# A change to a kernel

A Trainium2 kernel in raw Bass. Each change is traced through the code before it is run; then its result is given, and at the end why.

## The inputs

The reference program's inputs, by name, type and shape:

~~~text
L0_attn_x: float32 [8, 512, 128]
L0_attn_W_rvk: float32 [384, 128]
L0_attn_W_out: float32 [128, 128]
L0_attn_time_decay: float32 [128]
L0_attn_time_first: float32 [128]
L0_ffn_Win: float32 [128, 64]
L0_ffn_bin_: float32 [64]
L0_ffn_W1: float32 [64, 16]
L0_ffn_b1: float32 [64, 16]
L0_ffn_W2: float32 [64, 16]
L0_ffn_b2: float32 [64]
L0_ffn_Wout: float32 [64, 128]
L0_ffn_bout: float32 [128]
L0_c: float32 [8, 128]
L0_wmod: float32 [128, 768]
L1_attn_W_Q: float32 [128, 128]
L1_attn_W_K: float32 [128, 128]
L1_attn_W_V: float32 [128, 128]
L1_attn_W_O: float32 [128, 128]
L1_ffn_w_g: float32 [8, 128]
L1_ffn_c_fc: float32 [8, 128, 512]
L1_ffn_c_proj: float32 [8, 512, 128]
L1_c: float32 [8, 128]
L1_wmod: float32 [128, 768]
L2_attn_W_in: float32 [128, 128]
L2_attn_b_in: float32 [128]
L2_attn_W_qkva: float32 [2048, 128]
L2_attn_b_qkva: float32 [2048]
L2_attn_W_y: float32 [128, 512]
L2_attn_b_y: float32 [128]
L2_attn_W_out: float32 [128, 128]
L2_attn_b_out: float32 [128]
L2_attn_h0_re: float32 [8, 32, 32]
L2_attn_h0_im: float32 [8, 32, 32]
L2_ffn_gate_w: float32 [2, 128]
L2_ffn_w1: float32 [2, 128, 512]
L2_ffn_b1: float32 [2, 512]
L2_ffn_w2: float32 [2, 512, 128]
L2_ffn_b2: float32 [2, 128]
L2_ffn_sw1: float32 [128, 512]
L2_ffn_sb1: float32 [512]
L2_ffn_sw2: float32 [512, 128]
L2_ffn_sb2: float32 [128]
L2_c: float32 [8, 128]
L2_wmod: float32 [128, 768]
L3_attn_Wq: float32 [128, 1024]
L3_attn_Wk: float32 [128, 1024]
L3_attn_Wv: float32 [128, 256]
L3_attn_Wa: float32 [128, 8]
L3_attn_Wb: float32 [128, 8]
L3_attn_Wg: float32 [128, 256]
L3_attn_Wo: float32 [256, 128]
L3_attn_A_log: float32 [8]
L3_attn_dt_bias: float32 [8]
L3_attn_conv_q: float32 [1024, 4]
L3_attn_conv_k: float32 [1024, 4]
L3_attn_conv_v: float32 [256, 4]
L3_attn_o_norm_w: float32 [32]
L3_ffn_W_r: float32 [128, 128]
L3_ffn_W_k: float32 [128, 128]
L3_ffn_W_v: float32 [128, 128]
L3_ffn_mu_r: float32 [128]
L3_ffn_mu_k: float32 [128]
L3_c: float32 [8, 128]
L3_wmod: float32 [128, 768]
~~~

## The kernel

This version passes the check below. Parts that the changes do not touch are left out, as marked.

~~~python
from contextlib import ExitStack
import numpy as np
import concourse.bass as bass
from concourse import mybir
F32 = mybir.dt.float32
U32 = mybir.dt.uint32
ALU = mybir.AluOpType
ACT = mybir.ActivationFunctionType
AX = mybir.AxisListType
C = 128
B = 8
T = 512
# ... lines 13 to 17 left out
class Steps:
    def __init__(self, steps, stage, counts, unit=1):
        self.steps, self.stage, self.counts, self.unit, self.n = steps, stage, counts, unit, 0
    def did(self, name=None):
        self.n += self.unit
        if name is not None:
            self.counts[self.stage, self.steps.name, name] = self.n
        return self.unit
    def at(self, name):
        return self.counts.get((self.stage, self.steps.name, name), 1)
class Kernel:
    def __init__(self, nc, counts):
        self.nc, self.counts, self.stack, self.w = nc, counts, ExitStack(), {}
# ... lines 31 to 33 left out
    def sb(self, name, shape, dt=F32, stack=None):
        return (stack or self.stack).enter_context(self.nc.sbuf_tensor(name, shape, dt))
# ... lines 36 to 44 left out
class Norm:
    def __init__(self, k, st, tag, bank_c, bank_v, x, h, mod, shift, scale, tmp):
        self.k, self.st, self.tag, self.x, self.h, self.tmp = k, st, tag, x, h, tmp
        self.pc, self.pv = k.ps[:, bank_c, :], k.ps[:, bank_v, :]
        self.shift, self.scale = mod[:, shift:shift + 1], mod[:, scale:scale + 1]
# ... lines 50 to 55 left out
    def scalar(self, e):
# ... lines 57 to 63 left out
        e.activation(self.tmp[:, 2, :], self.tmp[:, 1, :], ACT.Exp, scale=-0.5).then_inc(act.steps, act.did(g + "rs"))
    def vector(self, e):
        pe, act, dve, pool, _ = self.st
        g = self.tag
        e.wait_ge(act.steps, act.at(g + "rs"))
        e.tensor_tensor(self.tmp[:, 1, :], self.pc, self.tmp[:, 2, :], ALU.mult).then_inc(dve.steps, dve.did())
        e.wait_ge(dve.steps, dve.n)
        e.tensor_scalar(self.h, self.tmp[:, 1, :], self.scale, self.shift, ALU.mult, ALU.add).then_inc(dve.steps, dve.did(g + "h"))
def ts(i, n):
    return slice(i * n, (i + 1) * n)
GROUPS = {
    "all": ["center", "mean", "ident"],
    "modulation": ["cT", "wmod"],
    "layers01": ["W_rvk", "W_out0", "decay", "time_first", "Win0", "bin_0", "W1_0", "b1_0", "W2_0", "b2_0", "Wout0",
# ... lines 78 to 84 stand in the diff
def place(k, a, names, stack):
    for name in names:
        k.w[name] = k.sb("w_" + name, list(a[name].shape), a[name].dtype, stack)
def load(k, a, group, stack):
    place(k, a, GROUPS[group], stack)
    pe, act, dve, pool, dma = k.stage("load_" + group)
    with k.nc.Block() as block:
        @block.sync
        def _(e):
            for name in GROUPS[group]:
                e.dma_start(k.w[name][:], a[name]).then_inc(dma.steps, dma.did("all"))
            e.wait_ge(dma.steps, dma.at("all"))
    k.end()
def load_weights(k, a):
    nc = k.nc
    place(k, a, GROUPS["all"], k.stack)
# ... lines 101 to 106 left out
    place(k, a, GROUPS["modulation"], scope)
    cT = k.sb("c_silu", [C, 4, B], stack=scope)
    with scope, nc.Block() as block:
# ... lines 110 to 117 left out
        def _(e):
            e.wait_ge(dma.steps, dma.at("all"))
            e.activation(cT[:], k.w["cT"][:], ACT.Exp, scale=-1.0).then_inc(act.steps, act.did("exp"))
# ... lines 121 to 182 left out
def layer0(k, q1, k1, v1, qbar, kbar):
    nc = k.nc
    with ExitStack() as s:
# ... lines 186 to 195 left out
        for pair in range(B // 2):
# ... lines 197 to 199 left out
            na, nb, nq = ([Norm(k, st, f"{tag}{l}", 4 * l, 4 * l + 1, xb[l][:], h[l][:], mod[l], shift, scale, tmp[l]) for l in range(2)]
                          for tag, mod, shift, scale in (("a", m0, SA, CA), ("b", m0, SB_, CB), ("q", m1, SA, CA)))
            with nc.Block() as block:
# ... lines 203 to 251 left out
                def _(e):
# ... lines 253 to 255 left out
                    for l in range(2):
                        e.wait_ge(pe.steps, pe.at(f"k{l}"))
                        e.activation(ks[l][:], bank(l, 2), ACT.Copy).then_inc(act.steps, act.did(f"k{l}"))
                        e.wait_ge(dve.steps, dve.at(f"er{l}"))
                        e.activation(er[l][:], er[l][:], ACT.Exp, scale=-1.0).then_inc(act.steps, act.did())
# ... lines 261 to 269 left out
                    for l in range(2):
# ... lines 271 to 273 left out
                        e.activation(d1[l][:], d1[l][:], ACT.Exp, scale=-1.0).then_inc(act.steps, act.did(f"inv{l}"))
                    for l in range(2):
                        nb[l].scalar(e)
                    for l in range(2):
# ... lines 278 to 280 left out
                        for j in range(8):
                            if l:
                                e.wait_ge(pe.steps, pe.at(f"read{j}" if j < 7 else "mlp0"))
                            e.activation(hid[:, j, :], er[l][:], ACT.Relu, bias=k.w["b1_0"][:, j:j + 1],
                                                  scale=k.w["W1_0"][:, j:j + 1]).then_inc(act.steps, act.did(f"hid{j}_{l}"))
# ... lines 286 to 290 left out
                    for l in range(2):
                        for i, dst in ((0, q1), (1, k1)):
                            e.wait_ge(pe.steps, pe.at(f"p{i}_{l}"))
                            e.activation(dst[:, batch(l), :].rearrange("p a t -> p (a t)"), bank(l, (2, 3, 0)[i]), ACT.Copy).then_inc(act.steps, act.did(f"cp{i}_{l}"))
# ... lines 295 to 382 left out
def block_attention(k, q1, k1, v1, idx_row):
# ... lines 384 to 386 left out
    with ExitStack() as s:
# ... lines 388 to 399 left out
        for group in range(T // 32 // BLOCKS):
            pe, act, dve, pool, dma = k.stage("attention")
            block_at = lambda q: group * BLOCKS + q
            with nc.Block() as block:
# ... lines 404 to 471 left out
                def _(e):
# ... lines 473 to 478 left out
                    for n in range(UNITS):
                        for r in range(4):
                            e.wait_ge(pe.steps, pe.at(f"pt{n}{r}"))
                            e.activation(pt[:, n % 2, ts(r, 4), :].rearrange("p a c -> p (a c)"),
                                         k.ps[0:NK, BANK_PT + r % 2, :], ACT.Copy).then_inc(act.steps, act.did(f"pt{n}{r}"))
# ... lines 484 to 530 left out
def attention_out(k, o1, h1, lg):
    nc = k.nc
    LANES = 4
    with ExitStack() as s:
# ... lines 535 to 537 left out
        for four in range(B // LANES):
# ... lines 539 to 542 left out
            with nc.Block() as block:
# ... lines 544 to 564 left out
                def _(e):
                    e.preload_act_table_set(EXP_LN)
                    for l in range(LANES):
                        n[l].scalar(e)
                        e.activation(flat(k.X[:, batch(l), :]), xb[l][:], ACT.Copy).then_inc(act.steps, act.did())
# ... lines 570 to 584 left out
def route(k, lg, gate_rows):
# ... lines 586 to 588 left out
    with ExitStack() as s:
# ... lines 590 to 600 left out
        rows = k.sb("rt_rows", [C, 2, C], stack=s)
        wide = lambda ap: ap.unsqueeze(2).to_broadcast([C, NT, E])
        pe, act, dve, pool, dma = k.stage("route")
        with nc.Block() as block:
            @block.vector
            def _(e):
# ... lines 607 to 643 left out
                e.wait_ge(pe.steps, pe.at("rows"))
                e.tensor_copy(rows[:].rearrange("p a t -> p (a t)"), k.ps[:, 2, 0:2 * C]).then_inc(dve.steps, dve.did("rows"))
            @block.scalar
            def _(e):
# ... lines 648 to 653 left out
                e.activation(pr[:, 0], lse[:], ACT.Exp, scale=-0.5).then_inc(act.steps, act.did())
                e.wait_ge(dve.steps, dve.at("log_second"))
                e.activation(pr[:, 1], pr[:, 1], ACT.Exp, scale=0.5).then_inc(act.steps, act.did("roots"))
            @block.tensor
            def _(e):
# ... lines 659 to 665 left out
                ins.then_inc(pe.steps, pe.did("rows"))
            @block.sync
            def _(e):
                e.wait_ge(dve.steps, dve.at("rows"))
                for i in range(2):
                    e.dma_start(gate_rows[ts(i, 4), :].rearrange("x (n t) -> (x n) t", t=C), rows[:, i, :]).then_inc(dma.steps, dma.did("rows"))
                e.wait_ge(dma.steps, dma.at("rows"))
# ... lines 673 to 750 left out
class Silu:
# ... lines 752 to 762 left out
    def scalar(self, e):
# ... lines 764 to 766 left out
        e.activation(a, a, ACT.Exp, scale=-1.0).then_inc(act.steps, act.did())
# ... lines 768 to 770 left out
        e.activation(a, a, ACT.Exp, scale=-1.0).then_inc(act.steps, act.did(g + "i"))
# ... lines 772 to 774 left out
def gla(k):
    nc = k.nc
    with ExitStack() as s:
        sb = lambda name, shape: k.sb("g_" + name, shape, stack=s)
# ... lines 779 to 798 left out
        H0, Hs = sb("H0", [C, 2, 96]), sb("H", [C, 16, 96])
        S, S2 = sb("S", [C, 2, 4, 2, 32]), sb("S2", [C, 256])
        y = sb("y", [C, 2, 2, T])
        P = [k.ps[:, i, :] for i in range(8)]
# ... lines 803 to 806 left out
        H = lambda n, g: H0[:, g] if n == 0 else Hs[:, n - 1]
# ... lines 808 to 819 left out
        ORDER = (("copy", 0), ("keys", 0), ("scores", 0), ("turn", "decays"), ("turn", "values"), ("gains", 0), ("scores", 1), ("make", "center"),
                 ("sums", 0), ("states", 0), ("gains", 1), ("make", "spread"), ("outputs", 0), ("turn", "run0"), ("make", "normed"), ("scores", 2),
                 ("sums", 1), ("states", 1), ("make", "hidden"), ("gains", 2), ("outputs", 1), ("turn", "run1"), ("make", "gate"), ("sums", 2),
                 ("states", 2), ("make", "gated"), ("turn", "blocks"), ("make", "project"), ("scores", 3), ("turn", "carry"), ("gains", 3),
                 ("outputs", 2), ("make", "units"), ("turn", "turned"), ("sums", 3), ("states", 3), ("out", "hidden"), ("outputs", 3),
                 ("out", "gate"), ("turn", "split"), ("out", "gated"), ("out", "last"))
        PRODUCTS = [(j, ri) for j in (2, 0, 1) for ri in range(2)]
        def stage(name, copy_g, sg, tg, mb, mg, ob):
            st = pe, act, dve, pool, dma = k.stage(name)
            has = {"copy": copy_g is not None, "turn": tg is not None, "make": mg is not None, "out": ob is not None}
            def in_turn(**does):
                for what, which in ORDER:
                    if has.get(what, sg is not None) and what in does:
                        if what != "make" or mg == 0 or which in ("project", "units"):
                            does[what](which)
            with nc.Block() as block:
                @block.gpsimd
                def _(e):
# ... lines 838 to 849 left out
                    def turn(what):
# ... lines 851 to 859 left out
                    in_turn(make=make, turn=turn)
                @block.tensor
                def _(e):
# ... lines 863 to 887 left out
                    def gains(i):
# ... lines 889 to 891 left out
                        for j in range(4):
# ... lines 893 to 895 left out
                            rows = ts(j, 32)
                            for part, h4 in ((part, h4) for part in range(2) for h4 in range(4)):
                                ins = e.matmul(P[2 * odd + 1][ts(h4, 32), 256 + j * 64:320 + j * 64], KT[rows, (KR, KI)[part], i, ts(h4, 32)],
                                               V[rows, i, 4 * sg + h4, (slice(32, 96), slice(0, 64))[part]], start=(part == 0), stop=(part == 1),
                                               tile_position=(32 * j, 32 * h4))
                        ins.then_inc(pe.steps, pe.did(f"g{i}"))
                    def outputs(i):
# ... lines 903 to 908 left out
                        for turn_ in range(4):
                            for part, second, bank in ((part, second, bank) for part in range(2) for second in range(2) for bank in range(2)):
                                j, h4 = (turn_ + bank) % 4, 2 * bank + second
                                rows, t = ts(j, 32), slice(i * C + 32 * j, i * C + 32 * j + 32)
                                ins = e.matmul(P[4 + bank][ts(second, 64), t], V[rows, i, 4 * sg + h4, (slice(32, 96), slice(0, 64))[part]],
                                               S[rows, i % 2, h4, part, :], start=(turn_ == 0 and part == 0), stop=False,
# ... lines 915 to 917 left out
                        for j, part, h4 in ((j, part, h4) for j in range(4) for part in range(2) for h4 in (0, 2, 1, 3)):
                            t = slice(i * C + 32 * j, i * C + 32 * j + 32)
                            ins = e.matmul(P[4 + h4 // 2][ts(h4 % 2, 64), t], H(4 * i + j, sg)[ts(h4, 32), (slice(32, 96), slice(0, 64))[part]],
# ... lines 921 to 923 left out
                    def turn(what):
# ... lines 925 to 968 left out
                    in_turn(keys=keys, scores=scores, gains=gains, outputs=outputs, turn=turn, make=make, out=out)
                @block.scalar
                def _(e):
                    def copy(_):
                        for pair in range(2):
                            e.activation(y[:, copy_g, pair], P[4 + pair], ACT.Copy).then_inc(act.steps, act.did(f"copy{pair}"))
                    def keys(_):
                        for r in range(2):
                            e.wait_ge(pe.steps, pe.at(f"kt{r}"))
                            e.activation(KT[:, r], P[6 + r].rearrange("p (i x) -> p i x", i=4), ACT.Copy).then_inc(act.steps, act.did(f"kt{r}"))
                    def inverse_of_one_plus_exp(a):
                        e.activation(a, a, ACT.Exp, scale=-1.0).then_inc(act.steps, act.did())
# ... lines 981 to 983 left out
                    def make(what):
# ... lines 985 to 987 left out
                        elif what == "spread":
# ... lines 989 to 991 left out
                            e.activation(tmp[:, 2, :], tmp[:, 1, :], ACT.Exp, scale=-0.5).then_inc(act.steps, act.did("normed"))
                        elif what == "gate":
# ... lines 994 to 996 left out
                            e.activation(a, a, ACT.Exp, scale=-1.0).then_inc(act.steps, act.did("z"))
# ... lines 998 to 1006 left out
                        elif what == "units":
# ... lines 1008 to 1013 left out
                            e.activation(rs[:], E3[:, mg], ACT.Exp, scale=-0.5).then_inc(act.steps, act.did("rs"))
                    def turn(what):
                        if what == "decays":
                            e.wait_ge(dve.steps, dve.at("unit"))
                            e.activation(unit[:, 0], unit[:, I], ACT.Copy, scale=-1.0).then_inc(act.steps, act.did("unit"))
                            e.wait_ge(dve.steps, dve.at("d0"))
                            e.activation(E[0][:], F[0][:], ACT.Exp, scale=-1.0).then_inc(act.steps, act.did())
# ... lines 1021 to 1029 left out
                        elif what == "values":
                            e.wait_ge(dve.steps, dve.at("v1"))
                            e.activation(V[:, :, ts(tg, 4), 0:32], V[:, :, ts(tg, 4), 64:96], ACT.Copy, scale=-1.0).then_inc(act.steps, act.did())
                        elif what == "carry":
                            e.wait_ge(dve.steps, dve.at("U"))
                            e.activation(U[:, 0], U[:, 2], ACT.Copy, scale=-1.0).then_inc(act.steps, act.did("U"))
                        elif what == "split":
                            for i in range(3):
                                e.wait_ge(dve.steps, dve.at(f"Q{i}"))
                                e.activation(Q[i][:, 0], Q[i][:, 2], ACT.Copy, scale=-1.0).then_inc(act.steps, act.did())
                    def out(what):
                        if what == "gate":
                            e.wait_ge(dve.steps, dve.at("yz"))
                            inverse_of_one_plus_exp(gate2[:])
                            e.activation(gate2[:], gate2[:], ACT.Exp, scale=-1.0).then_inc(act.steps, act.did("yz"))
# ... lines 1045 to 1048 left out
                    in_turn(copy=copy, keys=keys, make=make, turn=turn, out=out)
                @block.vector
                def _(e):
# ... lines 1052 to 1067 left out
                    def states(i):
                        e.wait_ge(pe.steps, pe.at(f"g{i}"))
                        for j in range(4):
                            c_ = 4 * i + j
                            new, end = H(c_ + 1, sg), 32 * c_ + 31
                            e.scalar_tensor_tensor(new[:, 32:96], H(c_, sg)[:, 32:96], F3[:, sg, end:end + 1],
# ... lines 1074 to 1097 left out
                    def turn(what):
# ... lines 1099 to 1121 left out
                        elif what in ("run0", "run1"):
# ... lines 1123 to 1130 left out
                            for x in (range(1, 8) if what == "run0" else range(8, 16)):
# ... lines 1132 to 1135 left out
                                e.tensor_tensor(cb[:, :, :, x], A1, A2, ALU.add).then_inc(dve.steps, dve.did("run"))
# ... lines 1137 to 1203 left out
                    in_turn(sums=sums, states=states, make=make, turn=turn, out=out)
# ... lines 1205 to 1226 left out
def routed_mlp(k):
    nc = k.nc
    with ExitStack() as s:
# ... lines 1230 to 1235 left out
        P = [k.ps[:, i, :] for i in range(8)]
# ... lines 1237 to 1242 left out
        with nc.Block() as block:
# ... lines 1244 to 1280 left out
            def _(e):
# ... lines 1282 to 1286 left out
                def roots(b):
# ... lines 1288 to 1290 left out
                    e.activation(tmp[b % 2][:, 2, :], tmp[b % 2][:, 1, :], ACT.Exp, scale=-0.5).then_inc(act.steps, act.did(f"rs{b}"))
# ... lines 1292 to 1294 left out
                for i, (b, p_, f) in enumerate(order):
# ... lines 1296 to 1299 left out
                    if b + 1 < B and NEXT.get(i % 12) == "center":
                        squares(b + 1)
                    elif b + 1 < B and NEXT.get(i % 12) == "mean":
# ... lines 1303 to 1330 left out
                e.wait_ge(dve.steps, dve.at("gate"))
                norm(0)
                masks(0)
                for b in range(1, B):
                    norm(b)
                    if b >= 2:
                        out(b - 2)
                    masks(b)
                out(B - 2)
                out(B - 1)
        k.end()
def delta_rule(k):
# ... lines 1343 to 1349 stand in the diff
        hp_of = lambda u: hp2[:, u // 2 % 2]
        QK = k.sb("d_QK", [C, 2, 12, T], stack=s)
        KT = k.sb("d_KT", [C, NT - 1, NH, C], stack=s)
        VG = k.sb("d_values_gates", [C, 2, NT, 256], stack=s)
        V, G = VG[:, 0], VG[:, 1]
        O = k.sb("d_O", [C, NT, NH, 32], stack=s)
        OT = k.sb("d_OT", [C, 2, T], stack=s)
        sq = k.sb("d_sq", [C, 4, T], stack=s)
        small = {n: k.sb("d_" + n, [C, NT, NH], stack=s) for n in
# ... lines 1359 to 1364 stand in the diff
        M = k.sb("d_M", [C, 4, 5, 4, 32], stack=s)
        A32, Y = (k.sb("d_" + n, [C, 4, 4, 32], stack=s) for n in ("A32", "Y"))
        F, X, W = (k.sb("d_" + n, [C, 2, 4, 32], stack=s) for n in ("F", "X", "W"))
        rv, zz, ze, o1 = (k.sb("d_" + n, [C, 2, 4, 32], stack=s) for n in ("r", "zz", "ze", "o1"))
        P = [k.ps[:, i, :] for i in range(8)]
        q = small
        pe, act, dve, pool, dma = k.stage("delta_start")
        w_plain = QK[:].rearrange("p c h t -> p (c h t)")[:, 20 * T:].rearrange("p (c f) -> p c f", c=2)
        with nc.Block() as block:
            @block.sync
            def _(e):
                e.dma_start(w_plain, k.dram["Wqk3"]).then_inc(dma.steps, dma.did("plain"))
                e.wait_ge(dma.steps, dma.at("plain"))
            @block.scalar
            def _(e):
                e.activation(neg_a[:], k.w["A_log"][:], ACT.Exp).then_inc(act.steps, act.did("a"))
            @block.vector
            def _(e):
                e.memset(hp2[:, :, 0:3], 0.0).then_inc(dve.steps, dve.did())
                for j in range(TAPS):
                    e.tensor_tensor(w_v[:, j], k.w["Wv3"][:], k.w["conv_v"][:, j], ALU.mult).then_inc(dve.steps, dve.did())
                e.wait_ge(act.steps, act.at("a"))
# ... lines 1387 to 1393 stand in the diff
                def _(e):
                    src = k.dram["conv_qk"][n].rearrange("(a j) f -> a j f", a=1)
# ... lines 1396 to 1404 stand in the diff
        inv, mk, few = v4(P[0][:, 0:128]), P[1], P[3]
        bank = lambda i: P[2]
        squares = lambda x: sq[:, x % 4]
        INVERT = [("x", 0)] + [(step, l) for l in range(1, 4) for step in "fx"] + [("f", 4), ("y", 4)]
        SOLVE = [("state", 0), ("solve", 0)] + [(step, j) for j in range(1, 4) for step in ("before", "solve")] + [("finish", 0)]
        MAKE = {0: 0, 3: 1, 6: 2}
        NI = len(INVERT)
        NU, TU = 2 * B, NT * NI
        def pieces_at():
            at = {}
            def put(u, turn, *piece, place=2):
                at.setdefault((TU * u + turn, place), []).append((u,) + piece)
            for turn in range(-6 * NI, NU * TU, NI):
                put(0, turn - 1, "table", 0)
            for u in range(NU):
                if u % 2 == 0:
                    for turn, x in ((-55, 1), (-54, 2), (-52, 3)):
                        put(u, turn, "norm", x)
                for turn, piece in ((-36, ("small", 0)), (-35, ("gate", 0)), (-33, ("gate", 1)), (-30, ("gate", 2)), (-27, ("gate", 3)), (-27, ("gate", 4))):
                    put(u, turn, *piece)
                for x in range(5):
# ... lines 1426 to 1432 stand in the diff
                for x in range(NT):
                    put(u, NI * x - 14, "values", x)
                    put(u, NI * x - 13, "values_done", x)
                    put(u, NI * x - 3, "scale", x)
                put(u, 16, "weigh", 0)
                for x in range(NT - 1):
                    put(u, NI * x - 11, "keys", x)
                    put(u, NI * x - 10, "keys_done", x)
                for turn, x in ((9, 0), (10, 1), (11, 2)):
                    put(u, TU + turn, "rms", x)
                if u % 2:
                    for turn, x in ((12, 0), (14, 1), (16, 2)):
                        put(u, TU + turn, "out", x)
            return at
        def all_units(name):
# ... lines 1448 to 1451 left out
            def in_turn(make, invert, solve, prepare):
                first, last = min(at)[0], max(at)[0]
                for turn in range(first, max(last, NU * TU + len(SOLVE)) + 1):
                    u, i, step = turn // TU, turn % TU // NI, turn % NI
                    for piece in at.get((turn, 0), ()):
                        prepare(*piece)
                    if turn >= 0 and step < len(SOLVE) and 0 < turn // NI <= NU * NT:
                        n = turn // NI - 1
                        solve(n // NT, n % NT, *SOLVE[step])
                    n = turn // NI + 1
                    if step in MAKE and 0 <= n < NU * NT:
                        make(n // NT, n % NT, MAKE[step])
                    for piece in at.get((turn, 1), ()):
                        prepare(*piece)
                    if 0 <= turn < NU * TU:
                        invert(u, i, *INVERT[step])
                    for piece in at.get((turn, 2), ()):
# ... lines 1469 to 1476 left out
            tap_bank = lambda run: P[4 + run % 2]
            def emptied(e, u, what, x):
# ... lines 1479 to 1482 left out
                on_dve = {("norm", 1): "nh", ("small", 0): "abread", ("gate", 2): "gc", ("out", 2): "x"}
# ... lines 1484 to 1488 left out
            with nc.Block() as block:
                @block.tensor
                def _(e):
                    def make(u, c, part):
                        n, g, t = chunk(u, c), u % 2, ts(c, C)
                        if part == 0:
# ... lines 1495 to 1498 left out
                            for h in range(4):
                                ins = e.matmul(mk[:, ts(h, C)], q["g"][:, c, 4 * g + h:4 * g + h + 1].to_broadcast([C, C]), k.w["upto3"][:], start=True, stop=True)
                            ins.then_inc(pe.steps, pe.did(f"gb{n}"))
                        else:
# ... lines 1503 to 1505 left out
                            for h in range(4):
                                H = 4 * (u % 3) + h
                                ins = e.matmul(mk[:, ts(h, C)], QK[:, 1, H, t], QK[:, part - 1, H, t], start=True, stop=True)
                            ins.then_inc(pe.steps, pe.did((f"kq{n}", f"kk{n}")[part - 1]))
                    def products(stationary, moving):
                        for h in range(4):
                            for j in range(4):
                                rows = ts(j, 32)
                                ins = e.matmul(inv[rows, h], stationary[rows, h], moving[rows, h], start=True, stop=True, tile_position=(32 * j, 32 * j))
# ... lines 1515 to 1531 left out
                    def solve(u, c, step, j):
                        n, g = chunk(u, c), u % 2
                        rows, a, y = ts(j, 32), (2 * c + g) % 6, (2 * c + g) % 4
                        b = bank(c)
                        if step == "state":
                            if u or c:
                                e.wait_ge(dve.steps, dve.at("out" + (chunk(u, c - 1) if c else chunk(u - 1, 3))))
                            if c:
                                e.wait_ge(dve.steps, dve.at(f"S{chunk(u, c - 1)}"))
                                for half, what in ((0, 1), (1, 0)):
                                    for h in range(4):
                                        ins = e.matmul(b[:, half * 128 + 32 * h:half * 128 + 32 * h + 32], QK[:, what, 4 * (u % 3) + h, ts(c, C)], S[:, 4 * g + h], start=True, stop=True)
                                ins.then_inc(pe.steps, pe.did(f"s{n}"))
                        elif step == "before":
                            e.wait_ge(dve.steps, dve.at(f"w{j - 1}{n}"))
                            for h in range(4):
                                ins = e.matmul(b[rows, ts(h, 32)], A[:, a, h, rows], W[:, g, h], start=True, stop=True, tile_position=(0, 32 * j))
                            ins.then_inc(pe.steps, pe.did(f"b{j}{n}"))
                        elif step == "solve":
# ... lines 1551 to 1553 left out
                            for h in range(4):
                                ins = e.matmul(b[rows, 256 + 32 * h:288 + 32 * h], Y[rows, y, h], rv[rows, g, h], start=True, stop=True,
# ... lines 1556 to 1566 left out
                    def prepare(u, what, x):
# ... lines 1568 to 1575 left out
                        elif what == "small":
                            emptied(e, u, "small", 0)
                            e.wait_ge(dve.steps, dve.at(f"u{u - g}nh"))
                            b = ring_bank(u, "small", 0)
                            for i in range(NT):
                                ins = e.matmul(b[:, ts(i, 16)], hp_of(u)[:, 3 + i * C:3 + i * C + C], k.w["Wab3"][:], start=True, stop=True)
                            ins.then_inc(pe.steps, pe.did(tag + "ab"))
                        elif what == "values":
                            emptied(e, u, "values", x)
                            cols, b = ts(g, 128), ring_bank(u, "values", x)
                            for j in range(TAPS):
                                e.matmul(b[:, 0:128], hp_of(u)[:, j + x * C:j + x * C + C], w_v[:, j, cols], start=(j == 0), stop=(j == TAPS - 1))
                            e.matmul(b[:, 128:256], hp_of(u)[:, 3 + x * C:3 + x * C + C], k.w["Wg3"][:, cols], start=True,
                                     stop=True).then_inc(pe.steps, pe.did(f"{tag}values{x}"))
# ... lines 1590 to 1600 stand in the diff
                            e.wait_ge(pool.steps, pool.at(f"{tag}sq{x}"))
                            if x == 0 and u:
                                e.wait_ge(dve.steps, dve.at(f"u{u - 1}ssq"))
                            row = 4 * (x % 2) + x // 2
                            e.matmul(few[0:8, :], k.w["picks"][:, row, :], squares(x), start=(x == 0), stop=(x == 7)).then_inc(pe.steps, pe.did(f"{tag}ss{x}"))
                        elif what == "norms" and x == 1:
                            e.wait_ge(dve.steps, dve.at(tag + "rows"))
                            for i in range(NT):
                                ins = e.matmul(few[:, ts(i, 8)], sq_rows[:, ts(i, C)], k.w["ident"][0:8, 0:8], start=True, stop=True)
                            ins.then_inc(pe.steps, pe.did(tag + "ssq"))
                        elif what == "gate" and x == 2:
                            hs = ts(g, 4)
# ... lines 1613 to 1615 left out
                            e.matmul(b[:, 0:16], k.w["upto3"][:], q["g"][:, :, hs], start=True, stop=True)
                            e.matmul(b[:, 16:32], k.w["ones3"][:], q["g"][:, :, hs], start=True, stop=True).then_inc(pe.steps, pe.did(tag + "cum"))
                        elif what == "keys":
# ... lines 1619 to 1621 left out
                            for h in range(4):
                                ins = e.transpose(b[:, ts(h, C)], QK[:, 1, 4 * (u % 3) + h, ts(x, C)], k.w["ident"][:])
                            ins.then_inc(pe.steps, pe.did(f"{tag}keys{x}"))
                        elif what == "out":
# ... lines 1626 to 1632 left out
                            else:
                                e.wait_ge(act.steps, act.at(f"{tag}oT1"))
                                for half in range(2):
                                    ins = e.matmul(b, k.w["Wo3"][:, half, :], OT[:, half], start=(half == 0), stop=(half == 1))
# ... lines 1637 to 1639 left out
                def _(e):
                    def make(u, c, part):
                        n, g = chunk(u, c), u % 2
                        a = (2 * c + g) % 4
                        if part == 0:
                            e.wait_ge(act.steps, act.at(f"d{n}"))
                            e.tensor_tensor(D[:, g], D[:, g], k.w["upto3"][:].unsqueeze(1).to_broadcast([C, 4, C]), ALU.mult).then_inc(pool.steps, pool.did(f"d{n}"))
                        elif part == 2:
                            e.wait_ge(act.steps, act.at(f"a{n}"))
                            for l, levels in enumerate((slice(0, 1), slice(1, 5))):
                                many = levels.stop - levels.start
                                e.tensor_tensor(M[:, a, levels], A32[:, a].unsqueeze(1).to_broadcast([C, many, 4, 32]),
                                                k.w["joins"][:, levels].unsqueeze(2).to_broadcast([C, many, 4, 32]), ALU.mult).then_inc(pool.steps, pool.did(f"c{l}{n}"))
                    def prepare(u, what, x):
                        tag, g = f"u{u}", u % 2
                        if what == "weigh":
# ... lines 1656 to 1658 left out
                            e.tensor_tensor(gate, gate, k.w["o_norm_w"][:].unsqueeze(1).unsqueeze(1).to_broadcast([C, NT, 4, 32]), ALU.mult).then_inc(pool.steps, pool.did(tag + "weighted"))
                        elif what == "taps_done":
# ... lines 1661 to 1664 left out
                            e.wait_ge(act.steps, act.at(f"{tag}run{x}"))
                            qk = QK[:, x % 2, 4 * (u % 3) + x // 2]
# ... lines 1667 to 1669 left out
                def _(e):
                    def make(u, c, part):
# ... lines 1672 to 1675 left out
                        elif part == 2:
                            e.wait_ge(dve.steps, dve.at(f"A{n}"))
                            for j in range(4):
                                e.activation(A32[ts(j, 32), (2 * c + g) % 4], A[ts(j, 32), (2 * c + g) % 6, :, ts(j, 32)], ACT.Copy).then_inc(act.steps, act.did(f"a{n}"))
                    def invert(u, c, step, l):
                        n, g = chunk(u, c), u % 2
                        if step == "f":
                            e.wait_ge(pe.steps, pe.at(f"f{l}{n}"))
                            e.activation(F[:, g], inv, ACT.Copy).then_inc(act.steps, act.did(f"f{l}{n}"))
                    def prepare(u, what, x):
                        tag, g = f"u{u}", u % 2
                        hs = ts(g, 4)
                        four = lambda n: q[n][:, :, hs]
                        if what == "norm" and x == 1:
                            e.wait_ge(pe.steps, pe.at(tag + "nc"))
                            e.activation(tmp[:, 0, :], ring_bank(u, "norm", 1), ACT.Square).then_inc(act.steps, act.did(tag + "nsq"))
                        elif what == "norm" and x == 2:
                            e.wait_ge(pe.steps, pe.at(tag + "nv"))
                            e.activation(tmp[:, 1, :], ring_bank(u, "norm", 2), ACT.Ln, bias=k.eps[:, 0:1]).then_inc(act.steps, act.did(tag + "nln"))
                            e.wait_ge(act.steps, act.at(tag + "nln"))
                            e.activation(tmp[:, 1, :], tmp[:, 1, :], ACT.Exp, scale=-0.5).then_inc(act.steps, act.did(tag + "nrs"))
                        elif what == "table":
                            e.preload_act_table_set(EXP_LN)
                        elif what == "values_done":
# ... lines 1700 to 1708 stand in the diff
                            e.activation(four("t"), four("t"), ACT.Exp).then_inc(act.steps, act.did())
                            e.wait_ge(act.steps, act.n)
                            e.activation(four("beta"), four("beta"), ACT.Ln, bias=1.0).then_inc(act.steps, act.did())
                            e.activation(four("sp"), four("t"), ACT.Ln, bias=1.0).then_inc(act.steps, act.did(tag + "sp"))
                            e.wait_ge(act.steps, act.n)
                            e.activation(four("beta"), four("beta"), ACT.Exp, scale=-1.0).then_inc(act.steps, act.did(tag + "beta"))
                        elif what == "gate" and x == 4:
                            e.wait_ge(dve.steps, dve.at(tag + "gc"))
                            e.activation(four("ga"), four("gc"), ACT.Exp).then_inc(act.steps, act.did())
                            e.activation(four("end"), four("end"), ACT.Exp).then_inc(act.steps, act.did())
                            e.activation(four("gtot"), four("gtot"), ACT.Exp).then_inc(act.steps, act.did(tag + "ga"))
                        elif what == "norms" and x == 3:
# ... lines 1721 to 1723 left out
                            e.activation(four("qn"), ssq[:, 0, :, hs], ACT.Exp, scale=-0.5).then_inc(act.steps, act.did())
                            e.activation(four("n2"), ssq[:, 1, :, hs], ACT.Exp, scale=-1.0).then_inc(act.steps, act.did())
                            e.activation(four("kn"), ssq[:, 1, :, hs], ACT.Exp, scale=0.5).then_inc(act.steps, act.did(tag + "norms"))
                        elif what == "keys_done":
                            e.wait_ge(pe.steps, pe.at(f"{tag}keys{x}"))
                            e.activation(KT[:, x, hs].rearrange("p h x -> p (h x)"), ring_bank(u, "keys", x), ACT.Copy).then_inc(act.steps, act.did(f"{tag}keys{x}"))
                        elif what == "rms" and x == 1:
# ... lines 1731 to 1734 left out
                            e.activation(ms, ms, ACT.Exp, scale=-0.5).then_inc(act.steps, act.did(tag + "rms"))
                        elif what == "out" and x < 2:
                            e.wait_ge(pe.steps, pe.at(f"{tag}oT{x}"))
                            e.activation(OT[:, x], ring_bank(u, "out", x), ACT.Copy).then_inc(act.steps, act.did(f"{tag}oT{x}"))
# ... lines 1739 to 1741 left out
                def _(e):
                    wide = lambda name_, c, g, w: q[name_][:, c, 4 * g:4 * g + 4].unsqueeze(2).to_broadcast([C, 4, w])
                    eye32 = k.w["eye32"][:].unsqueeze(1).to_broadcast([C, 4, 32])
# ... lines 1745 to 1766 left out
                    def invert(u, c, step, l):
                        n, g = chunk(u, c), u % 2
                        y = (2 * c + g) % 4
                        if l == 0:
                            e.wait_ge(pool.steps, pool.at(f"c0{n}"))
                            e.tensor_tensor(Y[:, y], eye32, M[:, y, 0], ALU.subtract).then_inc(dve.steps, dve.did(f"y0{n}"))
# ... lines 1773 to 1782 left out
                    def solve(u, c, step, j):
                        n, g = chunk(u, c), u % 2
                        rows, b, s_g = ts(j, 32), bank(c), S[:, ts(g, 4)]
                        if step == "state":
                            e.memset(W[:, g], 0.0).then_inc(dve.steps, dve.did())
                            v = v4(V[:, c, ts(g, 128)])
                            e.wait_ge(dve.steps, dve.at(f"u{u}scale{c}"))
# ... lines 1790 to 1800 left out
                        elif step == "before":
                            e.wait_ge(pe.steps, pe.at(f"b{j}{n}"))
                            e.tensor_tensor(rv[rows, g], rv[rows, g], v4(b[:, 0:128])[rows], ALU.subtract).then_inc(dve.steps, dve.did(f"r{j}{n}"))
                        elif step == "solve":
                            e.wait_ge(pe.steps, pe.at(f"w{j}{n}"))
                            e.tensor_copy(W[rows, g], v4(b[rows, 256:384])).then_inc(dve.steps, dve.did(f"w{j}{n}"))
# ... lines 1807 to 1820 left out
                            else:
                                if c < NT - 1:
                                    e.tensor_tensor(s_g, s_g, new, ALU.add).then_inc(dve.steps, dve.did(f"S{n}"))
                                e.tensor_tensor(o1[:, g], o1[:, g], res, ALU.add).then_inc(dve.steps, dve.did())
                                e.wait_ge(dve.steps, dve.n)
                                e.tensor_tensor(O[:, c, ts(g, 4)], o1[:, g], wide("qn", c, g, 32), ALU.mult).then_inc(dve.steps, dve.did(f"out{n}"))
                    def prepare(u, what, x):
                        tag, g = f"u{u}", u % 2
                        hs = ts(g, 4)
                        four = lambda n: q[n][:, :, hs]
                        if what == "norm" and x == 3:
                            b = u // 2
                            e.wait_ge(act.steps, act.at(tag + "nrs"))
# ... lines 1834 to 1839 stand in the diff
                                e.wait_ge(act.steps, act.at(tag + "norms"))
                            vals = v4(V[:, x, ts(g, 128)])
                            e.tensor_tensor(vals, vals, wide("kn", x, g, 32), ALU.mult).then_inc(dve.steps, dve.did(f"{tag}scale{x}"))
                        elif what == "gate" and x == 0:
                            e.wait_ge(pe.steps, pe.at(tag + "ab"))
                            ab = ring_bank(u, "small", 0)[:, 0:64].rearrange("p (i x) -> p i x", i=NT)
                            e.tensor_tensor(four("z"), ab[:, :, hs], k.w["dt_bias"][:, hs].unsqueeze(1).to_broadcast([C, NT, 4]), ALU.add).then_inc(dve.steps, dve.did())
                            e.tensor_scalar(four("beta"), ab[:, :, 8 + 4 * g:12 + 4 * g], LEAST, None, ALU.max).then_inc(dve.steps, dve.did(tag + "abread"))
                            e.wait_ge(dve.steps, dve.n)
                            e.tensor_scalar(four("t"), four("z"), -1.0, None, ALU.mult).then_inc(dve.steps, dve.did())
                            e.wait_ge(dve.steps, dve.n)
                            e.tensor_tensor(four("t"), four("t"), four("z"), ALU.min).then_inc(dve.steps, dve.did(tag + "negabs"))
# ... lines 1852 to 1865 left out
                        elif what == "norms" and x == 0:
                            e.wait_ge(pe.steps, pe.at(tag + "ss7"))
                            e.tensor_copy(sq_rows[:], few[0:8, :]).then_inc(dve.steps, dve.did(tag + "rows"))
# ... lines 1869 to 1902 left out
def channel_mix(k):
    nc = k.nc
    with ExitStack() as s:
# ... lines 1906 to 1908 left out
        P = [k.ps[:, i, :] for i in range(8)]
# ... lines 1910 to 1913 left out
        with nc.Block() as block:
# ... lines 1915 to 1950 left out
            def _(e):
# ... lines 1952 to 1961 left out
                def roots(b):
# ... lines 1963 to 1965 left out
                    e.activation(tmp[b % 2][:, 2, :], tmp[b % 2][:, 1, :], ACT.Exp, scale=-0.5).then_inc(act.steps, act.did(f"rs{b}"))
                def sigmoid(b):
                    v = rr[b % 2][:]
                    e.wait_ge(dve.steps, dve.at(f"r{b}"))
                    e.activation(v, v, ACT.Exp, scale=-1.0).then_inc(act.steps, act.did())
# ... lines 1971 to 1973 left out
                    e.activation(v, v, ACT.Exp, scale=-1.0).then_inc(act.steps, act.did(f"r{b}"))
# ... lines 1975 to 2021 left out
def build(nc, a, counts, upto=99, first=0):
    k = Kernel(nc, counts)
    k.dram = a
    with k.stack:
# ... lines 2026 to 2054 left out
        if first <= 5 <= upto:
            with ExitStack() as s:
                load(k, a, "delta", s)
# ... lines 2058 to 2068 left out
def layouts(i):
# ... lines 2070 to 2083 left out
    halves = lambda v: c(v.reshape(64, 8, 2).transpose(2, 0, 1).reshape(128, 8))
# ... lines 2085 to 2101 left out
    o["c_proj"] = c(i["L1_ffn_c_proj"].reshape(8, 4, C, C).transpose(2, 0, 1, 3))
    o["W_in2"] = c(i["L2_attn_W_in"].T)
    o["b_in2"] = c(i["L2_attn_b_in"][:, None])
    wq = i["L2_attn_W_qkva"].reshape(2, 4, 32, 4, 2, C)
    bq = i["L2_attn_b_qkva"].reshape(2, 4, 32, 4, 2)
    sel = [0, 1, 3]
    o["W_qka"] = c(wq[:, :, :, sel].transpose(5, 3, 4, 0, 1, 2).reshape(C, 3, 2, 2, C))
    o["b_qka"] = c(bq[:, :, :, sel].transpose(1, 2, 3, 4, 0).reshape(C, 3, 2, 2))
    o["W_v2"] = c(wq[:, :, :, 2].transpose(4, 0, 1, 3, 2).reshape(C, 512))
    o["b_v2"] = c(np.broadcast_to(bq[:, :, :, 2].transpose(0, 1, 3, 2).reshape(1, 512), (C, 512)))
    o["W_y2"] = c(i["L2_attn_W_y"].reshape(C, 4, 2, 32, 2).transpose(2, 4, 3, 1, 0).reshape(C, 4, C))
    o["b_y2"] = c(i["L2_attn_b_y"][:, None])
    o["W_out2"] = c(i["L2_attn_W_out"].T)
    o["b_out2"] = c(i["L2_attn_b_out"][:, None])
    h0 = np.stack([i["L2_attn_h0_re"], i["L2_attn_h0_im"]], 2)
    o["h0"] = c(h0.reshape(2, 4, 32, 64).transpose(1, 2, 0, 3).reshape(C, 2, 64))
    s_, t_ = np.arange(C)[:, None] % 32, np.arange(32)[None]
    same8 = (s_ // 8 == t_ // 8) & (s_ <= t_)
    half8 = (s_ // 16 == t_ // 16) & (s_ // 8 < t_ // 8)
    o["gla_mask"] = c(np.stack([same8, half8], 1).astype(np.float32))
    o["gate_w2"] = c(i["L2_ffn_gate_w"].T)
    o["w1_2"] = c(np.stack([*i["L2_ffn_w1"], i["L2_ffn_sw1"]], 1))
    o["w2_2"] = c(np.stack([*i["L2_ffn_w2"], i["L2_ffn_sw2"]], 0).reshape(3, 4, C, C).transpose(2, 0, 1, 3))
    o["b1_2"] = c(np.stack([*i["L2_ffn_b1"], i["L2_ffn_sb1"]], 0).reshape(3, 4, C).transpose(2, 0, 1))
# ... lines 2126 to 2131 stand in the diff
    o["Wg3"] = c(i["L3_attn_Wg"])
    o["Wab3"] = c(np.concatenate([i["L3_attn_Wa"], i["L3_attn_Wb"]], 1))
    o["Wo3"] = c(i["L3_attn_Wo"].reshape(2, C, C).transpose(1, 0, 2))
    for n in ("A_log", "dt_bias", "o_norm_w"):
        o[n] = rows(i["L3_attn_" + n])
    s_, t_ = np.arange(C)[:, None], np.arange(C)[None]
    joins = np.stack([(s_ // (2 * n) == t_ // (2 * n)) & (s_ // n < t_ // n) for n in (1, 2, 4, 8, 16)], 1)
    o["joins"] = np.tile(joins[0:32, :, 0:32].astype(np.float32), (4, 1, 1))
    o["eye32"] = np.tile(np.eye(32, dtype=np.float32), (4, 1))
    o["upto3"], o["ones3"] = o["upto"].copy(), o["ones"].copy()
    o["picks"] = rows(np.eye(8, dtype=np.float32))
    for n in "rkv":
# ... lines 2144 to 2160 left out
~~~

## The check

Each version is built for the chip and then run in the instruction-level simulator with its race detector on. The run must end, and the outputs must be finite and agree with the reference within bounds. A version can fail by a data race, a semaphore race, a deadlock, NaN or inf, wrong values, a read of memory that it has not written, or a refusal by the build. The simulator fills memory that was never written with NaN and refuses most reads of bytes that still belong to an earlier tile.

## Change 1, to the kernel above

~~~diff
--- before.py
+++ after.py
@@ -78,7 +78,7 @@
                  "bout_0", "W_Q", "W_K", "W_V", "W_O", "head_mask", "head_scale", "w_gate1", "rev8", "upto", "ones",
                  "c_fc", "c_proj"],
     "gla": ["W_in2", "b_in2", "W_qka", "b_qka", "W_v2", "b_v2", "W_y2", "b_y2", "W_out2", "b_out2", "h0", "gla_mask"],
-    "delta": ["Wv3", "Wg3", "Wab3", "Wo3", "A_log", "dt_bias", "conv_v", "o_norm_w", "joins", "eye32", "upto3", "ones3", "picks"],
+    "delta": ["conv_q", "Wv3", "Wg3", "Wab3", "Wo3", "A_log", "dt_bias", "conv_v", "o_norm_w", "joins", "eye32", "upto3", "ones3", "picks"],
     "mix": ["W_r3", "W_k3", "W_v3", "mu"],
     "mlp2": ["gate_w2", "w1_2", "w2_2", "b1_2", "b2_2"],
 }
@@ -1343,7 +1343,7 @@
     nc = k.nc
     TAPS, NH, NT = 4, 8, 4
     with ExitStack() as s:
-        w_qk = k.sb("d_w_qk", [C, TAPS, 2, 8 * C], stack=s)
+        w_q, w_k = k.sb("d_w_q", [C, 8 * C], stack=s), k.sb("d_w_k", [C, TAPS, 8 * C], stack=s)
         w_v = k.sb("d_w_v", [C, TAPS, 256], stack=s)
         neg_a = k.sb("d_neg_a", [C, NH], stack=s)
         hp2 = k.sb("d_hp", [C, 2, T + 3], stack=s)
@@ -1359,6 +1359,7 @@
                  ("beta", "z", "g", "t", "gc", "gam", "end", "ga", "qn", "kn", "gtot", "n2", "sp", "ms")}
         ssq = k.sb("d_ssq", [C, 2, NT, NH], stack=s)
         sq_rows = k.sb("d_square_rows", [8, T], stack=s)
+        cv = k.sb("d_conv", [C, T], stack=s)[:]
         S = k.sb("d_S", [C, NH, 32], stack=s)
         D = k.sb("d_D", [C, 2, 4, C], stack=s)
         A, Pm = (k.sb("d_" + n, [C, 6, 4, C], stack=s) for n in ("A", "P"))
@@ -1387,7 +1388,7 @@
                 e.tensor_scalar(neg_a[:], neg_a[:], -1.0, None, ALU.mult).then_inc(dve.steps, dve.did())
         k.end()
         taps = QK[:].rearrange("p c h t -> p (c h t)")[:, 0:TAPS * 8 * C].rearrange("p (j f) -> p j f", j=TAPS)
-        for n in range(2):
+        for n in (1,):
             pe, act, dve, pool, dma = k.stage(f"delta_taps{n}")
             with nc.Block() as block:
                 @block.sync
@@ -1396,9 +1397,10 @@
                     e.dma_start(taps, src.to_broadcast([C, TAPS, 8 * C])).then_inc(dma.steps, dma.did("taps"))
                 @block.vector
                 def _(e):
+                    e.tensor_copy(w_q[:], w_plain[:, 0]).then_inc(dve.steps, dve.did())
                     e.wait_ge(dma.steps, dma.at("taps"))
                     for j in range(TAPS):
-                        e.tensor_tensor(w_qk[:, j, n], w_plain[:, n], taps[:, j], ALU.mult).then_inc(dve.steps, dve.did())
+                        e.tensor_tensor(w_k[:, j], w_plain[:, n], taps[:, j], ALU.mult).then_inc(dve.steps, dve.did())
             k.end()
         f2 = lambda ap: ap.rearrange("p h t -> p (h t)")
         v4 = lambda ap: ap.rearrange("p (h t) -> p h t", h=4)
@@ -1426,7 +1428,11 @@
                     put(u, x - 9, "norms", x)
                 for x in range(32):
                     turn = NI * (x // 8) - 50 + x % 8
-                    put(u, turn, "taps", x, place={8: 0, 1: 1}.get(turn % NI, 2))
+                    if x % 8 in (0, 4, 5, 6, 7):
+                        put(u, turn, "taps", x, place={8: 0, 1: 1}.get(turn % NI, 2))
+                for x in range(0, 8, 2):
+                    for j in range(TAPS):
+                        put(u, NI * (x // 2) - 49 + max(j - 1, 0), "conv", TAPS * x + j, place=(2 if j == 0 else 1))
                 for x in range(8):
                     put(u, NI * (x // 2) - 46 + 4 * (x % 2), "taps_done", x, place=(1 if x % 2 == 0 else 2))
                     put(u, NI * (x // 2) - 42 + 2 * (x % 2), "squares", x)
@@ -1590,11 +1596,16 @@
                         elif what == "taps":
                             run, j = x // 4, x % 4
                             c, H, b = run % 2, 4 * g + run // 2, tap_bank(run)
-                            if x == 0:
-                                e.wait_ge(dve.steps, dve.at(f"u{u - g}nh"))
+                            if c == 0:
+                                if x == 0:
+                                    e.wait_ge(dve.steps, dve.at(f"u{u - g}nh"))
+                                if u or run:
+                                    e.wait_ge(dve.steps, dve.at(f"{tag}conv{TAPS * run - 5}" if run else f"u{u - 1}conv27"))
+                                e.matmul(b, w_q[:, ts(H, C)], hp_of(u)[:, 3:3 + T], start=True, stop=True).then_inc(pe.steps, pe.did(f"{tag}run{run}"))
+                                return
                             if j == 0 and (u or run > 1):
                                 e.wait_ge(act.steps, act.at(f"{tag}run{run - 2}" if run > 1 else f"u{u - 1}run{run + 6}"))
-                            ins = e.matmul(b, w_qk[:, j, c, ts(H, C)], hp_of(u)[:, j:j + T], start=(j == 0), stop=(j == TAPS - 1))
+                            ins = e.matmul(b, w_k[:, j, ts(H, C)], hp_of(u)[:, j:j + T], start=(j == 0), stop=(j == TAPS - 1))
                             if j == TAPS - 1:
                                 ins.then_inc(pe.steps, pe.did(f"{tag}run{run}"))
                         elif what == "squares":
@@ -1700,9 +1711,16 @@
                             e.wait_ge(pe.steps, pe.at(f"{tag}values{x}"))
                             e.activation(VG[:, :, x, ts(g, 128)], ring_bank(u, "values", x)[:, 0:256].rearrange("p (v x) -> p v x", v=2),
                                          ACT.Silu).then_inc(act.steps, act.did(f"{tag}values{x}"))
+                        elif what == "conv" and x % TAPS == 0:
+                            run = x // TAPS
+                            e.wait_ge(pe.steps, pe.at(f"{tag}run{run}"))
+                            e.activation(cv, tap_bank(run), ACT.Copy, scale=k.w["conv_q"][:, 4 * g + run // 2, 3:4]).then_inc(act.steps, act.did(f"{tag}conv{x}"))
                         elif what == "taps_done":
-                            e.wait_ge(pe.steps, pe.at(f"{tag}run{x}"))
-                            e.activation(QK[:, x % 2, 4 * (u % 3) + x // 2], tap_bank(x), ACT.Silu).then_inc(act.steps, act.did(f"{tag}run{x}"))
+                            if x % 2 == 0:
+                                e.wait_ge(dve.steps, dve.at(f"{tag}conv{TAPS * x + 3}"))
+                            else:
+                                e.wait_ge(pe.steps, pe.at(f"{tag}run{x}"))
+                            e.activation(QK[:, x % 2, 4 * (u % 3) + x // 2], cv if x % 2 == 0 else tap_bank(x), ACT.Silu).then_inc(act.steps, act.did(f"{tag}run{x}"))
                         elif what == "gate" and x == 0:
                             e.wait_ge(dve.steps, dve.at(tag + "negabs"))
                             e.activation(four("beta"), four("beta"), ACT.Exp, scale=-1.0).then_inc(act.steps, act.did())
@@ -1834,6 +1852,14 @@
                             e.tensor_tensor(tmp[:, 0, :], ring_bank(u, "norm", 1), tmp[:, 1, :], ALU.mult).then_inc(dve.steps, dve.did(tag + "nx"))
                             e.wait_ge(dve.steps, dve.at(tag + "nx"))
                             e.tensor_scalar(hp_of(u)[:, 3:], tmp[:, 0, :], k.mod[:, 3, CA, b:b + 1], k.mod[:, 3, SA, b:b + 1], ALU.mult, ALU.add).then_inc(dve.steps, dve.did(tag + "nh"))
+                        elif what == "conv" and x % TAPS:
+                            run, late = x // TAPS, x % TAPS
+                            if late == 1:
+                                e.wait_ge(act.steps, act.at(f"{tag}conv{TAPS * run}"))
+                            else:
+                                e.wait_ge(dve.steps, dve.at(f"{tag}conv{x - 1}"))
+                            e.scalar_tensor_tensor(cv[:, late:], tap_bank(run)[:, 0:T - late], k.w["conv_q"][:, 4 * g + run // 2, 3 - late:4 - late], cv[:, late:],
+                                                   ALU.mult, ALU.add).then_inc(dve.steps, dve.did(f"{tag}conv{x}"))
                         elif what == "scale":
                             e.wait_ge(act.steps, act.at(f"{tag}values{x}"))
                             if x == 0:
@@ -2126,6 +2152,7 @@
     o["b2_2"] = c(np.stack([*i["L2_ffn_b2"], i["L2_ffn_sb2"]], 1))
     rows = lambda v: c(np.broadcast_to(v[None], (C,) + v.shape))
     o["Wqk3"] = c(np.stack([i["L3_attn_Wq"], i["L3_attn_Wk"]], 1))
+    o["conv_q"] = rows(c(i["L3_attn_conv_q"].reshape(8, C, 4).transpose(1, 0, 2)))
     o["conv_qk"] = c(np.stack([i["L3_attn_conv_q"].T, i["L3_attn_conv_k"].T], 0))
     o["Wv3"] = c(i["L3_attn_Wv"])
     o["conv_v"] = rows(c(i["L3_attn_conv_v"].T))
~~~

### Trace

1. The hunks, in order.
- `GROUPS["delta"]` gains `"conv_q"`, so `place` makes an SBUF tensor `w_conv_q` with the shape of `a["conv_q"]`, and `load` copies it in.
- `w_qk` [C, 4, 2, 1024] becomes `w_q` [C, 1024] and `w_k` [C, 4, 1024].
- `cv` [C, 512] is new in SBUF.
- The tap stage runs for `n = 1` only. DVE copies `w_plain[:, 0]` into `w_q` and scales the k half into `w_k`.
- The schedule drops taps 1 to 3 of even runs and adds "conv" pieces, four for each even run.
- PE: an even run is one matmul into `tap_bank(run)`, which is `P[4]`, after waits on `conv` counts.
- ACT: `conv` with j = 0 writes `cv` with a per-partition scale. `taps_done` reads `cv` for even x.
- DVE: `conv` with j = 1 to 3 adds shifted products into `cv`.
- The host layout adds `o["conv_q"]`.

2. Tap stage. `w_plain` starts at element 20*512 = 10240 of QK's 12288, so it has 2048 elements: two blocks of 1024. `taps` covers 0 to 4095, so the two do not overlap. `w_plain` is filled in `delta_start`, where sync waits `dma.at("plain")` before the stage ends. The added `tensor_copy` of `w_plain[:, 0]` therefore reads written bytes. `w_q` is read by matmuls of a later stage, after `k.end()`. The stage `delta_taps0` is gone, and the printed lines show no wait naming it. No fault here.

3. Schedule. NI is 1 + 6 + 2 = 9. For run 0 of a unit, the matmul is put at turn -50. The ACT piece is at -49 place 2, DVE j = 1 at -49 place 1, j = 2 at -48, j = 3 at -47, and `taps_done` 0 is at -46 place 1. For run 6 everything moves by 27: -23, -22, -22, -21, -20 and -19. Each piece follows its producer in turn order, except DVE j = 1, which stands at place 1 of the turn whose place 2 holds its ACT producer.

4. Can that exception form a cycle? Turn -49 has step 5 modulo 9, and `INVERT[5]` is `("f", 3)`. ACT's `f` step waits `pe.at(f"f{l}{n}")`. The list puts `("x", 2)`, the preceding step of the inversion, in the turn before. DVE has that step behind it before it stops at place 1. The PE lines for `f` are left out, but nothing printed makes `f3` depend on DVE work of the same turn. No cycle is shown.

5. Bank reuse. Even runs all use `P[4]`. Run 2 waits `conv{4*2-5}` = `conv3`, the last DVE read of run 0. Run 4 waits `conv11`, and run 6 waits `conv19`. Run 0 of the next unit waits `u{u-1}conv27`, the last DVE read of run 6. ACT's `conv0` read precedes `conv1` through `act.at(f"{tag}conv{TAPS * run}")`, so ACT and DVE are ordered on the bank. These names match `did(f"{tag}conv{x}")` with x = 3, 11, 19, 27. Odd runs stay in `P[5]` with their old wait on `run{run-2}`, still issued by `taps_done`.

6. `cv` reuse. ACT's j = 0 write for run 2 comes after ACT's own `taps_done` 0 read (turn -46 against -40). The three DVE additions are chained by `dve.at(f"{tag}conv{x - 1}")`, and `taps_done` waits `conv{4*x+3}`. The sum itself is right: tap 3 is unshifted, while `late` = 1 to 3 uses tap `3 - late` on columns 0 to T - late.

7. The scale operand: what shape is `k.w["conv_q"]`? The source array has 1024 rows and 4 taps, because `conv_qk` stacks its `.T`, and each slice is copied as [4, 8*C]. `reshape(8, C, 4).transpose(1, 0, 2)` gives (128, 8, 4), which already has partitions first. The new line then wraps it: `rows(c(...))`, with `rows = lambda v: c(np.broadcast_to(v[None], (C,) + v.shape))`. That prepends another axis, so the result is (128, 128, 8, 4). The same helper confirms this elsewhere: `rows(np.eye(8))` is read as `k.w["picks"][:, row, :]`, three axes from a two-axis input.

8. The reads treat it as three axes. In `k.w["conv_q"][:, 4 * g + run // 2, 3:4]`, for u = 0 and run 0, index 0 falls on the 128-channel axis, `3:4` falls on the axis of 8 heads, and the tap axis of 4 stays whole. The result is [128, 1, 4], not [128, 1]. For g = 1 and run 6 the index is 7, in range, and the shape is still [128, 1, 4]. On DVE, `3 - late:4 - late` gives `2:3`, `1:2` and `0:1`, again each [128, 1, 4].

9. Is that operand legal? On the Trainium skill's ScalarE page, a scale is an immediate or a `[128,1]` per-partition pointer operand. On its VectorE page a scalar operand is a constant or a [P, 1] operand. Four values per partition are neither. Does any line reduce the operand to one column first? The printed calls pass the slice straight to `scale=` and to the scalar position of `scalar_tensor_tensor`. The suspicion is not closed. The first such instruction is traced when the kernel is built.

10. Space. `w_conv_q` takes 128*8*4*4 = 16384 bytes per partition where 128 bytes would hold one copy for each channel. Growth is 16384 + 4096 + 16384 + 2048 - 32768 = 6144 bytes. The declarations of `tmp`, `k.X`, `k.mod` and others are left out, so the total cannot be formed. An overflow would also be a refusal by the build, but it is not needed for the finding.

11. If the builder took only the start address of the slice, what would run? For run 0 the value would be channel 0, head 3, tap 0, equal on every partition, because the outer axis is a broadcast. The correct factor varies by partition and uses tap 3. The q convolution would then be finite and wrong. That is the fallback outcome, met only in a run.

12. Weighing. The synchronisation of the new path closes at steps 4 to 6. The fault is the extra axis from `rows`, which makes every conv scalar a [128, 1, 4] operand. The forecast is that the build refuses the first `conv` activation or the first `scalar_tensor_tensor`, with wrong values as the lesser possibility should the shape go unchecked.

Verdict before the run: the build refuses it (chance of passing: 3 in 100).

### Result

The version was refused by the build.

~~~text
AssertionError: ran out of SBUF while allocating tensor d_r (dt.float32[128, 2, 4, 32]); need 1024B, have 160B (base=229184, top=229344)
  line 2084, in build: delta_rule(k)
  line 1369, in delta_rule: rv, zz, ze, o1 = (k.sb("d_" + n, [C, 2, 4, 32], stack=s) for n in ("r", "zz", "ze", "o1"))
  line 1369, in <genexpr>: rv, zz, ze, o1 = (k.sb("d_" + n, [C, 2, 4, 32], stack=s) for n in ("r", "zz", "ze", "o1"))
  line 35, in sb: return (stack or self.stack).enter_context(self.nc.sbuf_tensor(name, shape, dt))
~~~

## Trying a fix

Step 7 found the extra axis that `rows` adds, and step 10 sized it: `w_conv_q` holds 16384 bytes per partition instead of 128. That 16256-byte excess leaves `d_r` 160B where it needs 1024B. The layout must stay (128, 8, 4), so only the `rows` wrapper goes.

~~~diff
--- before.py
+++ after.py
@@ -2153,5 +2153,5 @@
     rows = lambda v: c(np.broadcast_to(v[None], (C,) + v.shape))
     o["Wqk3"] = c(np.stack([i["L3_attn_Wq"], i["L3_attn_Wk"]], 1))
-    o["conv_q"] = rows(c(i["L3_attn_conv_q"].reshape(8, C, 4).transpose(1, 0, 2)))
+    o["conv_q"] = c(i["L3_attn_conv_q"].reshape(8, C, 4).transpose(1, 0, 2))
     o["conv_qk"] = c(np.stack([i["L3_attn_conv_q"].T, i["L3_attn_conv_k"].T], 0))
     o["Wv3"] = c(i["L3_attn_Wv"])
~~~

The change now shrinks SBUF by 10112 bytes per partition against the passing kernel, so all allocations should fit. The slices on ACT and DVE become [128, 1], with channels on partitions and taps 3 down to 0 as the sum requires. The remaining risks are a refusal of `ACT.Copy` with a pointer scale, and a wait cycle through left-out lines at turn -49. Neither is shown by the printed code, so passing is likely. Chance of passing: 87 in 100.

The patched version passed the check.

The pass confirms that the build now fits in SBUF. It also shows that the check accepts `ACT.Copy` with a [128, 1] scale and that no wait cycle arises at turn -49, the two risks of the forecast. The patched version was not run on a chip. The patch cures the fault for the check: `w_conv_q` shrinks to 128 bytes per partition. It adds no order and gives up no part of the change.

## Why change 1 failed

The deciding rule, that an allocation must fit the space remaining, comes from the message. `place` sizes each weight from `a[name].shape`, and `load(k, a, "delta", s)` runs before `delta_rule` takes its own tensors, so an oversized weight surfaces at a later tensor that is itself unchanged. Before the change the q taps were loaded into a view of `QK` and multiplied into `w_qk`, and no SBUF weight was sized from a `conv_q` layout.

On a chip. The build refuses this version, so no program exists and nothing reaches a chip.

The trace in hindsight. The forecast of a build refusal was right, but by a wrong mechanism: step 7 found the faulty line and step 10 the true route, which it set aside.

Step 9, "The first such instruction is traced when the kernel is built": the allocation stopped the build before any conv instruction. Step 10 calls the overflow "not needed for the finding"; it was the failure. Its 16384 and 6144 recount correctly, and the total did rest on left-out declarations. Step 12, "the build refuses the first `conv` activation", should read an SBUF refusal in `delta_rule`.

Whether the [128, 1, 4] scalar would be refused was not run, nor was step 11's fallback. The patched version has neither: its scalar is [128, 1]. Its pass gives no sign against steps 4 to 6 in the simulator.

To carry over. When a change adds a weight whose SBUF tensor is sized from the host array's shape, work out that shape through every helper and count its bytes per partition: a broadcast helper applied to an array already laid out by partition multiplies the footprint, here by 128.
